# A change to a kernel

A Trainium2 kernel in raw Bass. Each change is traced through the code before it is run; then its result is given, and at the end why.

## The inputs

From the reference program:

~~~python
kernel_name = 'mk_gnn_preln_d1_gnn_r8_5bf8d1'
_drawn_inputs = setup_inputs
def setup_inputs(seed: int=0):
    np.random.seed(seed)
    _w = jnp.asarray
    def _rec_inputs():
        import jax
        import jax.numpy as jnp
        _gk = jax.random.key(seed)
        x = -0.000202 + 1 * jax.random.normal(jax.random.fold_in(_gk, 1), (12500, 128), jnp.float32)
        src = jax.random.randint(jax.random.fold_in(_gk, 2), (400000,), 0, 12500, jnp.int32)
        dst = jnp.minimum((12500 * jax.random.uniform(jax.random.fold_in(_gk, 3), (400000,)) ** 2.0).astype(jnp.int32), 99999)
        _o = jnp.argsort(dst, stable=True)
        src = src[_o]
        dst = dst[_o]
        edge_attr_64 = 0.000155561 + 1.00019 * jax.random.normal(jax.random.fold_in(_gk, 11), (400000, 64), jnp.float32)
        return (x, src, dst, edge_attr_64)
    x, src, dst, edge_attr_64 = _rec_inputs()
    def _L0_gnn_setup():
        import jax, jax.numpy as jnp
        import numpy as np
        N_NODES, N_EDGES = (6250, 75000)
        NODE_DIM, EDGE_DIM = (128, 64)
        H, HD = (4, 32)
        key = jax.random.key(seed)
        k = jax.random.split(key, 6)
        node_features = jax.random.normal(k[0], (N_NODES, NODE_DIM), jnp.float32)
        edge_indices = jax.random.randint(k[1], (2, N_EDGES), 0, N_NODES, jnp.int32)
        edge_features = jax.random.normal(k[2], (N_EDGES, EDGE_DIM), jnp.float32)
        W_node = jax.random.normal(k[3], (H * HD, NODE_DIM), jnp.float32) / np.sqrt(NODE_DIM).astype(np.float32)
        W_edge = jax.random.normal(k[4], (H * HD, EDGE_DIM), jnp.float32) / np.sqrt(EDGE_DIM).astype(np.float32)
        a = jax.random.normal(k[5], (H, 3 * HD), jnp.float32)
        return {'node_features': node_features, 'edge_indices': edge_indices, 'edge_features': edge_features, 'W_node': W_node, 'W_edge': W_edge, 'a': a}
    _L0_gnn_all = _L0_gnn_setup()
    _L0_gnn_in = {k: v for k, v in _L0_gnn_all.items() if k in ('W_node', 'W_edge', 'a')}
    del _L0_gnn_all
    return {'x': x, 'src': src, 'dst': dst, 'edge_attr_64': edge_attr_64, 'L0_gnn_W_node': _L0_gnn_in['W_node'], 'L0_gnn_W_edge': _L0_gnn_in['W_edge'], 'L0_gnn_a': _L0_gnn_in['a']}
def setup_inputs(seed=0):
    import zlib
    import numpy as np
    out = dict(_drawn_inputs(seed))
    spreads = {}
    factors = {}
    for name, (base, spread) in spreads.items():
        noise = np.random.default_rng([zlib.crc32(name.encode()), seed]).standard_normal(out[name].shape)
        drawn = base * np.exp(spread * noise) if base else spread * noise
        out[name] = jnp.asarray(drawn.astype(out[name].dtype))
    for name, factor in factors.items():
        out[name] = (out[name] * factor).astype(out[name].dtype)
    return out
~~~

## The kernel

This version passes the check below. Parts that the changes do not touch are left out, as marked.

~~~python
from contextlib import ExitStack
import concourse.bass as bass
from concourse import mybir
F32 = mybir.dt.float32
BF16 = mybir.dt.bfloat16
I32 = mybir.dt.int32
ALU = mybir.AluOpType
ACT = mybir.ActivationFunctionType
AX_X = mybir.AxisListType.X
P = 128
CHUNK = 25
SLOTS = CHUNK + 1
GROUP = 7
OUT_GROUP = 14
EPS = 1e-5
SLOPE = 0.2
def gnn_kernel(nc, x, src, dst_runs, dst, heads, run_edges, feats, w_node, w_node_t, w_edge, a_cols, out):
    E, N, D = dst.shape[0] * dst.shape[1], out.shape[0], out.shape[1]
    H = 4
    HD = D // H
    FE = w_edge.shape[1]
    RUN = E // P
    T = RUN // CHUNK
    PAIRS = SLOTS // 2
    KT = N // P
    HW = HD + 1
    W = H * HW
    RW = W + H
    HEADS, HEAD = dst.shape
    QT = HEADS // P
    assert HEADS == QT * P and RUN == T * CHUNK and T % 2 == 1 and N == KT * P and KT % (2 * GROUP) == 0
    table = nc.dram_tensor("table", (N, W), F32).ap()
    tgt_table = nc.dram_tensor("tgt_table", (N, H), F32).ap()
    first_edge = nc.dram_tensor("first_edge", (N, 1), I32).ap()
    seeds = nc.dram_tensor("seeds", (E + N, H), F32).ap()
    running = nc.dram_tensor("running", (E + P, RW), F32).ap()
    table_v = table.rearrange("(p k) w -> p k w", p=P)
    tgt_table_v = tgt_table.rearrange("(p k) h -> p (k h)", p=P)
    first_edge_v = first_edge.rearrange("(p k) o -> p (k o)", p=P)
    seeds_v = seeds[0:E, :].rearrange("(p c) h -> p (c h)", p=P)
    running_v = running[0:E, :].rearrange("(p c) w -> p (c w)", p=P)
    x_v = x.rearrange("(p k) d -> p (k d)", p=P)
    out_v = out.rearrange("(p k) d -> p (k d)", p=P)
    with ExitStack() as ctx:
        def sb(name, shape, dt=F32):
            return ctx.enter_context(nc.sbuf_tensor(name, shape, dt))
        def sem(name):
            return ctx.enter_context(nc.semaphore(name))
# ... lines 49 to 54 left out
        ident = sb("ident", [P, P])
# ... lines 56 to 72 left out
        some = sb("some", [P, KT])
        none_n = sb("none_n", [P, KT])
        spare = sb("spare", [P, KT])
        seed_at = sb("seed_at", [P, KT])
        last_at = sb("last_at", [P, KT])
        tgt_all = sb("tgt_all", [P, KT, H])
        seed_idx = sb("seed_idx", [P, 2, GROUP], I32)
        seed_val = sb("seed_val", [P, 2, GROUP, H])
        last_idx = sb("last_idx", [P, 2, OUT_GROUP], I32)
        xg = sb("xg", [P, 2, GROUP, D])
        st = sb("st", [P, GROUP, 6])
        mv = sb("mv", [P, 2, GROUP, 2])
        var = sb("var", [P, GROUP])
        dev = sb("dev", [P, 2, GROUP])
        rstd = sb("rstd", [P, GROUP])
        ht = sb("ht", [P, GROUP * D])
        tab = sb("tab", [P, 2, GROUP, RW])
        re_i = sb("re_i", [P, 5], I32)
        re = sb("re", [P, 5])
# ... lines 92 to 108 left out
        rows = sb("rows", [P, 2, CHUNK, W])
# ... lines 110 to 116 left out
        expd = sb("expd", [P, 2, H, CHUNK])
        fade = sb("fade", [P, 2, H, SLOTS])
        fade_w = sb("fade_w", [P, 2, H, HW, SLOTS])
        terms = sb("terms", [P, H, HW, SLOTS])
        sums = sb("sums", [P, 2, H, HW, SLOTS])
        dump = sb("dump", [P, 2, CHUNK, RW])
        probe_rows = [dump[:, :, :, :].rearrange("p b c w -> p (b c w)")[:, 0:GROUP * HEAD].rearrange("p (i e) -> p i e", e=HEAD),
                      sums[:, :, :, :, :].rearrange("p b h w s -> p (b h w s)")[:, 0:GROUP * HEAD].rearrange("p (i e) -> p i e", e=HEAD)]
        probe_rows = [r.bitcast(I32) for r in probe_rows]
        zeros = fade_w[:, :, :, :, :].rearrange("p b h w s -> p (b h w s)")[:, 0:RUN * H // 2]
        def as_groups(buffer, width):
            return buffer[:, 0:2 * OUT_GROUP * width].rearrange("p (b k w) -> p b k w", b=2, k=OUT_GROUP)
        fin_rows = as_groups(dump[:, :, :, :].rearrange("p b c w -> p (b c w)"), RW)
        x_g = as_groups(rows[:, :, :, :].rearrange("p b c w -> p (b c w)"), D)
        y_g = as_groups(fade_w[:, :, :, :, :].rearrange("p b h w s -> p (b h w s)"), D)
        d1 = sb("d1", [P, OUT_GROUP, H])
        d2 = sb("d2", [P, OUT_GROUP, H])
        fin_top = sb("fin_top", [P, OUT_GROUP, H])
        run_spare_i = sb("run_spare_i", [P, 1], I32)
# ... lines 136 to 141 left out
        tail_s = sb("tail_s", [P, H, HW])
        merged = sb("merged", [P, RW])
        banks = ctx.enter_context(nc.psum_tensor("banks", [P, 8, 512], F32))
        def pair(name):
            return [sem(f"{name}{b}") for b in range(2)]
        heads_in, weights_in, edges_in = sem("heads_in"), sem("weights_in"), sem("edges_in")
        zeros_set, seeds_zeroed = sem("zeros_set"), sem("seeds_zeroed")
        node_iota, ident_zero, ident_set, ones_set, ids_ready = sem("node_iota"), sem("ident_zero"), sem("ident_set"), sem("ones_set"), sem("ids_ready")
        cleared, spread_a, vectors, weights_ready = sem("cleared"), sem("spread_a"), sem("vectors"), sem("weights_ready")
        shifted, held = sem("shifted"), sem("held")
        located, pool_past, dve_past = sem("located"), sem("pool_past"), sem("dve_past")
        heads_moved, compared, pieces_summed, piece_ready, probe_in, probed = sem("heads_moved"), sem("compared"), sem("pieces_summed"), sem("piece_ready"), pair("probe_in"), sem("probed")
        x_in, x_stats, x_aggr, x_var, x_dev, x_rstd, x_normed = pair("x_in"), sem("x_stats"), sem("x_aggr"), sem("x_var"), sem("x_dev"), sem("x_rstd"), sem("x_normed")
        transposed, ht_ready, projected, tab_ready, table_out, tgt_kept = pair("transposed"), sem("ht_ready"), sem("projected"), sem("tab_ready"), pair("table_out"), sem("tgt_kept")
        tgt_out, node_step, nodes_placed, first_out = sem("tgt_out"), sem("node_step"), sem("nodes_placed"), sem("first_out")
        edge_step, tail_diag, tail_spread, same_ready, tail_ready, tail_end_in, tail_step = (
            sem("edge_step"), sem("tail_diag"), sem("tail_spread"), sem("same_ready"), sem("tail_ready"), sem("tail_end_in"), sem("tail_step"))
        run_seed_in, staged, seed_out, seeds_ready = sem("run_seed_in"), sem("staged"), pair("seed_out"), sem("seeds_ready")
        src_in, dstc_in, seed_in, feat_in, rows_in = pair("src_in"), pair("dstc_in"), pair("seed_in"), pair("feat_in"), pair("rows_in")
# ... lines 161 to 173 left out
        block = ctx.enter_context(nc.Block())
        def at_least(eng, s, value):
            if not (isinstance(value, int) and value <= 0):
                eng.wait_ge(s, value)
        def pairwise(eng, n, step, lagging=None, lag=1):
            def both(t, b, before):
                step(t, b, before)
                if lagging and not (isinstance(t, int) and t < lag):
                    if lag == 1:
                        lagging(t - 1, 1 - b, before if b else before - 1)
                    else:
                        lagging(t - 2, b, before - 1)
            peeled = 2 + n % 2
            for t in range(peeled):
                both(t, t % 2, t // 2)
            with eng.Fori(0, (n - peeled) // 2) as j:
                for i in range(2):
                    both(peeled + 2 * j + i, (peeled + i) % 2, (peeled + i) // 2 + j)
            if lagging:
                for t in range(n - lag, n):
                    lagging(t, t % 2, t // 2)
        NG = KT // GROUP
        NO = KT // OUT_GROUP
        assert NG % 2 == 0 and NO % 2 == 1
        @block.sync
        def _(sp):
            sp.dma_start(heads_i[:, :], heads).then_inc(heads_in, 16)
            sp.dma_start(wn[:, :], w_node).then_inc(weights_in, 16)
            sp.dma_start(wc[:, 0:W].rearrange("p (h w) -> p h w", h=H)[:, :, 0:HD],
                         w_node_t.rearrange("p (h w) -> p h w", h=H)).then_inc(weights_in, 16)
            for half in range(2):
                sp.dma_start(we2[:, half, :], w_edge).then_inc(weights_in, 16)
            sp.dma_start(ac[:, :], a_cols).then_inc(weights_in, 16)
            sp.dma_start(re_i[:, :], run_edges).then_inc(edges_in, 16)
            def load_x(g, b, before):
                at_least(sp, transposed[b], before)
                sp.dma_start(xg[:, b, :, :], x_v[:, bass.ds(g * (GROUP * D), GROUP * D)].rearrange("p (k d) -> p k d", k=GROUP)).then_inc(x_in[b], 16)
            def store_rows(g, b, before):
                sp.wait_ge(tab_ready, g + 1)
                sp.dma_start(table_v[:, bass.ds(g * GROUP, GROUP), :], tab[:, b, :, 0:W]).then_inc(table_out[b], 16)
            def load_inputs(t, b):
                sp.dma_start(src_c[:, b, :], src[:, bass.ds(t * CHUNK, CHUNK)]).then_inc(src_in[b], 16)
                sp.dma_start(dst_c[:, b, :], dst_runs[:, bass.ds(t * CHUNK, SLOTS)]).then_inc(dstc_in[b], 16)
                sp.dma_start(feat_c[:, b, :, :].rearrange("p i e -> p (i e)"), feats[bass.ds(t * P, P), :]).then_inc(feat_in[b], 16)
            def load_and_zero(g, b, before):
                load_x(g, b, before)
                if isinstance(g, int) and g == 1:
                    sp.wait_ge(zeros_set, 1)
                    for half in range(2):
                        sp.dma_start(seeds_v[:, half * (RUN * H // 2):(half + 1) * (RUN * H // 2)], zeros).then_inc(seeds_zeroed, 16)
            pairwise(sp, NG, load_and_zero, store_rows, lag=2)
            for b in range(2):
                load_inputs(b, b)
            sp.wait_ge(tgt_kept, NG)
            sp.dma_start(tgt_table_v, tgt_all[:, :, :].rearrange("p k h -> p (k h)")).then_inc(tgt_out, 16)
            sp.wait_ge(located, 1)
            sp.dma_start(fe[0:P - 1, KT:KT + 1], fe[1:P, 0:1]).then_inc(shifted, 16)
            sp.wait_ge(nodes_placed, 1)
            sp.dma_start(first_edge_v, fe_i[:, :]).then_inc(first_out, 16)
            sp.wait_ge(run_seed_in, 16)
            for b in range(2):
                sp.wait_ge(seed_out[b], 16 * GROUP * NG // 2)
            sp.dma_start(seeds_v[:, 0:H], run_seed[:, :]).then_inc(seeds_ready, 16)
            sp.wait_ge(seeds_ready, 16)
            def store_running(t, b, before):
                sp.wait_ge(dump_ready, t + 1)
                sp.dma_start(running_v[:, bass.ds(t * (CHUNK * RW), CHUNK * RW)],
                             dump[:, b, :, :].rearrange("p c w -> p (c w)")).then_inc(dumped[b], 16)
            def load_chunk(t, b, before):
                at_least(sp, terms_ready, t - 1)
                if not isinstance(t, int) or t >= 2:
                    load_inputs(t, b)
                sp.dma_start(seed_c[:, b, :, :], seeds_v[:, bass.ds(t * (CHUNK * H), CHUNK * H)].rearrange("p (c h) -> p c h", h=H)).then_inc(seed_in[b], 16)
            pairwise(sp, T, load_chunk, store_running, lag=2)
            def load_x_again(g, b, before):
                at_least(sp, y_ready, g - 1)
                sp.dma_start(x_g[:, b, :, :], x_v[:, bass.ds(g * (OUT_GROUP * D), OUT_GROUP * D)].rearrange("p (k d) -> p k d", k=OUT_GROUP)).then_inc(xg_in[b], 16)
            def store_y(g, b, before):
                sp.wait_ge(y_ready, g + 1)
                sp.dma_start(out_v[:, bass.ds(g * (OUT_GROUP * D), OUT_GROUP * D)], y_g[:, b, :, :].rearrange("p k d -> p (k d)")).then_inc(y_out[b], 16)
            sp.wait_ge(terms_ready, T)
            pairwise(sp, NO, load_x_again, store_y, lag=2)
# ... lines 256 to 258 left out
        def _(pool):
            def gather(to, rows_of, idx):
                return pool.indirect_dma_start(to, None, rows_of, bass.IndirectOffsetOnAxis(ap=idx, axis=0))
            def scatter(rows_of, idx, values):
                return pool.indirect_dma_start(rows_of, bass.IndirectOffsetOnAxis(ap=idx, axis=0), values, None)
            pool.iota(node_i[:, :], pattern=[[1, KT + 1]], base=0, channel_multiplier=KT).then_inc(node_iota, 1)
            pool.iota(group_i[:, :, :], pattern=[[1, GROUP], [KT, P]], base=0, channel_multiplier=0).then_inc(node_iota, 1)
            pool.iota(run_spare_i[:, :], pattern=[[0, 1]], base=E, channel_multiplier=1).then_inc(node_iota, 1)
            pool.memset(ident[:, :], 0.0).then_inc(ident_zero, 1)
            pool.memset(ones[:, :], 1.0).then_inc(ones_set, 1)
            pool.wait_ge(ident_zero, 1)
            pool.affine_select(out=ident[:, :], in_=ident[:, :], compare_op=ALU.not_equal, fill=1.0, base=0,
                               pattern=[[-1, P]], channel_multiplier=1).then_inc(ident_set, 1)
            pool.memset(zeros, 0.0).then_inc(zeros_set, 1)
            def probe(s, b, before):
                at_least(pool, probed, GROUP * (s - 1))
                pool.wait_ge(piece_ready, s + 1)
                pool.sem_inc(pool_past, 1)
                for i in range(GROUP):
                    gather(probe_rows[b][:, i, :], dst, piece_i[:, b, i:i + 1]).then_inc(probe_in[b], 16)
            pairwise(pool, NG, probe)
            def place_seeds():
                pool.wait_ge(edges_in, 16)
                pool.wait_ge(tgt_out, 16)
                gather(run_seed[:, :], tgt_table, re_i[:, 0:1]).then_inc(run_seed_in, 16)
                pool.wait_ge(seeds_zeroed, 32)
                def scatter_seeds(g, b, before):
                    pool.wait_ge(staged, 2 * g + 2)
                    pool.sem_inc(pool_past, 1)
                    for i in range(GROUP):
                        scatter(seeds, seed_idx[:, b, i:i + 1], seed_val[:, b, i, :]).then_inc(seed_out[b], 16)
                pairwise(pool, NG, scatter_seeds)
                pool.wait_ge(first_out, 16)
                pool.wait_ge(tail_ready, 1)
                gather(tail_end_i[:, :], first_edge, tail_next_i[:, :]).then_inc(tail_end_in, 16)
            for b in range(2):
                pool.wait_ge(table_out[b], 16 * NG // 2)
            def gather_chunk(t, b, before):
                pool.wait_ge(src_in[b], 16 * (before + 1))
                pool.sem_inc(pool_past, 1)
                for c in range(CHUNK):
                    gather(rows[:, b, c, :], table, src_c[:, b, c:c + 1]).then_inc(rows_in[b], 16)
            def gather_and_seed(t, b, before):
                gather_chunk(t, b, before)
                if isinstance(t, int) and t == 0:
                    place_seeds()
# ... lines 305 to 312 left out
            def gather_last(g, b, before):
                pool.wait_ge(last_staged, g + 1)
                at_least(pool, y_ready, g - 1)
                pool.sem_inc(pool_past, 1)
                for i in range(OUT_GROUP):
                    gather(fin_rows[:, b, i, :], running[0:E, :], last_idx[:, b, i:i + 1]).then_inc(fin_in[b], 16)
            pairwise(pool, NO, gather_last)
        @block.tensor
        def _(pe):
            pe.wait_ge(weights_in, 16 * 5)
            pe.wait_ge(spread_a, H)
            pe.matmul(banks[:, 7, 0:2 * H], wn[:, :], ab[:, 0:2, :].rearrange("p j h -> p (j h)"), start=True, stop=True).then_inc(vectors, 1)
            pe.matmul(banks[:, 7, 2 * H:3 * H], we2[:, :, :].rearrange("p a f -> p (a f)"), ab[:, 2, :], start=True, stop=True).then_inc(vectors, 1)
            pe.wait_ge(tail_diag, 1)
            pe.wait_ge(ones_set, 1)
            pe.matmul(banks[:, 6, 0:P], ones[:, :], diag[:, 0, :], start=True, stop=True).then_inc(tail_spread, 1)
            pe.wait_ge(ident_set, 1)
            pe.wait_ge(weights_ready, 3)
            pe.wait_ge(same_ready, 1)
            def sum_pieces(g, b, before):
                pe.wait_ge(compared, g + 1)
                at_least(pe, piece_ready, g)
                for i in range(GROUP):
                    for q in range(QT):
                        last = pe.matmul(banks[:, 7, i:i + 1], past[:, q, i, :], ones_b[:, :], start=(q == 0), stop=(q == QT - 1))
                last.then_inc(pieces_summed, 1)
            def project(g, b, before):
                pe.wait_ge(x_normed, g + 1)
                at_least(pe, ht_ready, 2 * g)
                for i in range(GROUP):
                    last = pe.transpose(banks[:, 2 * b + i // 4, (i % 4) * P:(i % 4 + 1) * P], xg[:, b, i, :], ident[:, :])
                last.then_inc(transposed[b], 1)
                pe.wait_ge(ht_ready, 2 * g + 2)
                at_least(pe, tab_ready, g)
                for i in range(GROUP):
                    last = pe.matmul(banks[:, 4 + i // 3, (i % 3) * RW:(i % 3 + 1) * RW], ht[:, i * P:(i + 1) * P], wc[:, :],
                                     start=True, stop=True)
                last.then_inc(projected, 1)
            pairwise(pe, NG, sum_pieces, project)
            pe.wait_ge(tab_ready, NG)
            def score_chunk(t, b, before):
                pe.wait_ge(feat_in[b], 16 * (before + 1))
                for i in range(PAIRS):
                    last = pe.matmul(banks[:, b, i * 2 * H:(i + 1) * 2 * H], feat_c[:, b, i, :],
                                     wscore[:, :, :].rearrange("p a h -> p (a h)"), start=True, stop=True)
                last.then_inc(scores_ready, 1)
            pairwise(pe, T, score_chunk)
            pe.wait_ge(gmax_diag, 1)
            pe.matmul(banks[:, 2, :], ones[:, :], diag[:, :, :].rearrange("p h q -> p (h q)"), start=True, stop=True).then_inc(gmax_spread, 1)
            pe.wait_ge(tail_scaled, 1)
            pe.matmul(banks[:, 3, 0:W], same[:, :], tail_s[:, :, :].rearrange("p h w -> p (h w)"), start=True, stop=True).then_inc(tail_sums, 1)
        @block.scalar
        def _(act):
            def count_piece(s, b, before):
                act.wait_ge(probe_in[b], 16 * GROUP * (before + 1))
                for i in range(GROUP):
                    at_least(act, probed, s * GROUP + i - 1)
                    act.activation(signs[:, (b + i) % 2, :], probe_rows[b][:, i, :], ACT.Sign, bias=half_id[:, bass.ds(s * GROUP + i, 1)], scale=-1.0,
                                   accum_out=below[:, bass.ds(s * GROUP + i, 1)]).then_inc(probed, 1)
            def deviation(g, b, before):
                act.wait_ge(x_var, g + 1)
                at_least(act, x_rstd, g - 1)
                act.activation(dev[:, b, :], var[:, :], ACT.Sqrt).then_inc(x_dev, 1)
            def relu(g, b, before):
                act.wait_ge(transposed[b], before + 1)
                at_least(act, projected, g)
                flat = banks[:, 2 * b:2 * b + 2, :].rearrange("p a n -> p (a n)")
                act.activation(ht[:, 0:4 * P], flat[:, 0:4 * P], ACT.Relu).then_inc(ht_ready, 1)
                act.activation(ht[:, 4 * P:GROUP * P], flat[:, 4 * P:GROUP * P], ACT.Relu).then_inc(ht_ready, 1)
            def relu_and_count(g, b, before):
                relu(g, b, before)
                count_piece(g, b, before)
            pairwise(act, NG, deviation, relu_and_count)
            act.wait_ge(nodes_placed, 3)
            act.wait_ge(tgt_kept, NG)
            def stage_seeds(g, b, before):
                at_least(act, seed_out[b], 16 * GROUP * before)
                act.activation(seed_idx[:, b, :], seed_at[:, bass.ds(g * GROUP, GROUP)], ACT.Copy).then_inc(staged, 1)
                act.activation(seed_val[:, b, :, :], tgt_all[:, bass.ds(g * GROUP, GROUP), :], ACT.Copy).then_inc(staged, 1)
            pairwise(act, NG, stage_seeds)
            def exps(t, b):
                act.wait_ge(expo_ready, t + 1)
                act.activation(expd[:, :, :, :], expo[:, :, :, :], ACT.Exp).then_inc(exps_ready, 1)
            def widen(t, b):
                act.wait_ge(fade_ready, t + 1)
                at_least(act, summed, t - 1)
                act.activation(fade_w[:, b, :, :, :], fade[:, b, :, None, :].to_broadcast([P, H, HW, SLOTS]), ACT.Copy).then_inc(fade_wide, 1)
            def carry(t, b):
                act.wait_ge(summed, t)
                act.activation(terms[:, :, :, 0], sums[:, 1 - b, :, :, CHUNK], ACT.Copy).then_inc(carried, 1)
            def empty(t, b, before):
                act.wait_ge(summed, t + 1)
                at_least(act, dumped[b], 16 * before)
                act.activation(dump[:, b, :, 0:W].rearrange("p c (h w) -> p h w c", h=H), sums[:, b, :, :, 1:SLOTS], ACT.Copy)
                act.activation(dump[:, b, :, W:RW].rearrange("p c h -> p h c"), top[:, b, :, 1:SLOTS], ACT.Copy).then_inc(dump_ready, 1)
            def weights(t, b, before):
                exps(t, b)
                widen(t, b)
                if not (isinstance(t, int) and t == 0):
                    carry(t, b)
# ... lines 413 to 415 left out
            def stage_last(g, b, before):
                at_least(act, fin_in[b], 16 * OUT_GROUP * before)
                act.activation(last_idx[:, b, :], last_at[:, bass.ds(g * OUT_GROUP, OUT_GROUP)], ACT.Copy).then_inc(last_staged, 1)
            def fin_exps(g, b, before):
                act.wait_ge(fin_exp_in, g + 1)
                act.activation(d1[:, :, :], fin_top[:, :, :], ACT.Exp, scale=-1.0).then_inc(fin_exp, 1)
            pairwise(act, NO, stage_last, fin_exps)
        @block.vector
        def _(dve):
# ... lines 425 to 435 left out
            def compare(s, b, before):
                at_least(dve, heads_moved, s)
                at_least(dve, pieces_summed, s)
                for q in range(QT):
                    last = dve.tensor_scalar(past[:, q, :, :], group_id[:, :, :], head[:, b, q:q + 1], None, ALU.is_gt)
                last.then_inc(compared, 1)
                dve.tensor_scalar(head[:, 1 - b, :], head[:, b, :], -float(GROUP), None, ALU.add).then_inc(heads_moved, 1)
            def find_piece(s, b, before):
                dve.wait_ge(pieces_summed, s + 1)
                at = bass.ds(s * GROUP, GROUP)
                dve.tensor_scalar(piece[:, at], banks[:, 7, 0:GROUP], -1.0, 0.0, ALU.add, ALU.max)
                at_least(dve, probe_in[b], 16 * GROUP * before)
                dve.tensor_scalar(piece_i[:, b, :], banks[:, 7, 0:GROUP], -1.0, 0.0, ALU.add, ALU.max).then_inc(piece_ready, 1)
            dve.wait_ge(cleared, 2)
            dve.wait_ge(weights_in, 16 * 5)
# ... lines 451 to 453 left out
            dve.tensor_copy(wc[:, 0:W].rearrange("p (h w) -> p h w", h=H)[:, :, HD], banks[:, 7, 0:H])
            dve.tensor_copy(wc[:, W:RW], banks[:, 7, H:2 * H]).then_inc(weights_ready, 1)
            for half in range(2):
                dve.tensor_copy(wscore[FE * half:FE * (half + 1), half, :], banks[FE * half:FE * (half + 1), 7, 2 * H:3 * H]).then_inc(weights_ready, 1)
            step = 0
            def link(s, ins):
                nonlocal step
                step += 1
                ins.then_inc(s, 1)
                dve.wait_ge(s, step)
# ... lines 464 to 470 left out
            link(edge_step, dve.tensor_tensor(bt[:, 2:3], bt[:, 0:1], bt[:, 1:2], ALU.mult))
            link(edge_step, dve.tensor_scalar(bt[:, 3:4], bt[:, 2:3], -1.0, 1.0, ALU.mult, ALU.add))
            link(edge_step, dve.tensor_tensor(rep[:, :], bt[:, 3:4], cont[:, :], ALU.mult))
            dve.tensor_scalar(tail_next_i[:, :], re[:, 1:2], 1.0, None, ALU.add).then_inc(tail_ready, 1)
            dve.wait_ge(ident_set, 1)
            dve.tensor_scalar(diag[:, 0, :], ident[:, :], tail_id[:, 0:1], None, ALU.mult).then_inc(tail_diag, 1)
            dve.wait_ge(tail_spread, 1)
            dve.tensor_scalar(same[:, :], banks[:, 6, 0:P], tail_id[:, 0:1], None, ALU.is_equal).then_inc(same_ready, 1)
            def moments(g, b, before):
                dve.wait_ge(x_in[b], 16 * (before + 1))
                at_least(dve, x_normed, g - 1)
                for i in range(GROUP):
                    last = dve.bn_stats(st[:, i, :], xg[:, b, i, :])
                last.then_inc(x_stats, 1)
                dve.wait_ge(x_stats, g + 1)
                dve.sem_inc(dve_past, 1)
                for i in range(GROUP):
                    last = dve.bn_aggr(mv[:, b, i, :], st[:, i, :])
                last.then_inc(x_aggr, 1)
                at_least(dve, x_dev, g)
                dve.wait_ge(x_aggr, g + 1)
                dve.tensor_scalar(var[:, :], mv[:, b, :, 1], EPS, None, ALU.add).then_inc(x_var, 1)
            def normalize(g, b, before):
                dve.wait_ge(x_dev, g + 1)
                dve.reciprocal(rstd[:, :], dev[:, b, :]).then_inc(x_rstd, 1)
                dve.wait_ge(x_rstd, g + 1)
                for i in range(GROUP):
                    last = dve.tensor_scalar(xg[:, b, i, :], xg[:, b, i, :], mv[:, b, i, 0:1], rstd[:, i:i + 1], ALU.subtract, ALU.mult)
                last.then_inc(x_normed, 1)
            def take_rows(g, b, before):
                dve.wait_ge(projected, g + 1)
                at_least(dve, table_out[b], 16 * before)
                dve.tensor_copy(tab[:, b, 0:GROUP - 1, :].rearrange("p (a i) w -> p a (i w)", i=3), banks[:, 4:6, 0:3 * RW])
                dve.tensor_copy(tab[:, b, GROUP - 1, :], banks[:, 6, 0:RW]).then_inc(tab_ready, 1)
                dve.wait_ge(tab_ready, g + 1)
                dve.tensor_scalar(tgt_all[:, bass.ds(g * GROUP, GROUP), :], tab[:, b, :, W:RW], 1.0, None, ALU.mult).then_inc(tgt_kept, 1)
            def find_and_measure(t, b, before):
                compare(t, b, before)
                moments(t, b, before)
                find_piece(t, b, before)
            def normalize_and_take(t, b, before):
                normalize(t, b, before)
                if not (isinstance(t, int) and t == 0):
                    take_rows(t - 1, 1 - b, before if b else before - 1)
            pairwise(dve, NG, find_and_measure, normalize_and_take)
            take_rows(NG - 1, 1, NG // 2 - 1)
            step = 0
            link(node_step, dve.memset(fe[:, KT:KT + 1], float(E)))
            dve.wait_ge(probed, KT)
            link(node_step, dve.tensor_scalar(below[:, :], below[:, :], 0.5, HEAD / 2, ALU.mult, ALU.add))
            dve.scalar_tensor_tensor(fe[:, 0:KT], piece[:, :], float(HEAD), below[:, :], ALU.mult, ALU.add).then_inc(located, 1)
            dve.wait_ge(shifted, 16)
            link(node_step, dve.tensor_tensor(deg[:, :], fe[:, 1:KT + 1], fe[:, 0:KT], ALU.subtract))
            link(node_step, dve.tensor_scalar(some[:, :], deg[:, :], 0.0, None, ALU.is_gt))
            link(node_step, dve.tensor_scalar(none_n[:, :], deg[:, :], -1.0, float(E), ALU.mult, ALU.add))
            link(node_step, dve.tensor_scalar(spare[:, :], node_id[:, 0:KT], float(E), None, ALU.add))
            link(node_step, dve.tensor_tensor(seed_at[:, :], fe[:, 0:KT], spare[:, :], ALU.subtract))
            link(node_step, dve.tensor_tensor(seed_at[:, :], seed_at[:, :], some[:, :], ALU.mult))
            dve.tensor_copy(fe_i[:, :], fe[:, 0:KT]).then_inc(nodes_placed, 1)
            dve.tensor_tensor(seed_at[:, :], seed_at[:, :], spare[:, :], ALU.add).then_inc(nodes_placed, 1)
            dve.tensor_scalar(last_at[:, :], fe[:, 1:KT + 1], -1.0, 0.0, ALU.add, ALU.max).then_inc(nodes_placed, 1)
            dve.memset(keep[:, :, 0], 0.0)
            for b in range(2):
                dve.memset(fade[:, b, :, 0], 0.0)
                dve.memset(top[:, b, :, :], 0.0)
            dve.memset(tgt_s[:, :, CHUNK], 0.0)
            dve.memset(terms[:, :, :, 0], 0.0).then_inc(carries, 1)
            dve.wait_ge(carries, 1)
            def scan(dst_ap, factors, plus, combine):
                return dve.tensor_tensor_scan(dst_ap, factors, plus, 0.0, ALU.mult, combine)
            def flat(ap):
                return ap.rearrange("p h s -> p (h s)")
            def flat4(ap):
                return ap.rearrange("p h w s -> p (h w s)")
            def chunk(t, b, before):
                at_least(dve, summed, t)
                dve.wait_ge(dstc_in[b], 16 * (before + 1))
                dve.tensor_tensor(keep[:, :, 1:SLOTS], dst_c[:, b, None, 1:SLOTS].to_broadcast([P, H, CHUNK]),
                                  dst_c[:, b, None, 0:CHUNK].to_broadcast([P, H, CHUNK]), ALU.is_equal).then_inc(kept, 1)
                dve.wait_ge(seed_in[b], 16 * (before + 1))
                dve.tensor_copy(seed_s[:, :, 0], tgt_s[:, :, CHUNK])
# ... lines 552 to 556 left out
                dve.wait_ge(scores_ready, t + 1)
                dve.tensor_tensor(att[:, :, :], banks[:, b, 0:CHUNK * H].rearrange("p (c h) -> p h c", h=H), tgt_s[:, :, 1:SLOTS], ALU.add).then_inc(added, 1)
                dve.wait_ge(added, t + 1)
                dve.wait_ge(rows_in[b], 16 * CHUNK * (before + 1))
                rows_h = rows[:, b, :, :].rearrange("p c (h w) -> p h w c", h=H)
                dve.tensor_tensor(att[:, :, :], att[:, :, :], rows_h[:, :, HD, :], ALU.add).then_inc(scored, 1)
                dve.wait_ge(scored, t + 1)
                dve.scalar_tensor_tensor(att[:, :, :], att[:, :, :], SLOPE, att[:, :, :], ALU.mult, ALU.max).then_inc(leaked, 1)
                dve.wait_ge(leaked, t + 1)
                dve.tensor_copy(att_s[:, :, 0], top[:, 1 - b, :, CHUNK])
                dve.tensor_scalar(att_s[:, :, 1:SLOTS], att[:, :, :], 0.0, None, ALU.max).then_inc(floored, 1)
                dve.wait_ge(floored, t + 1)
                at_least(dve, dump_ready, t - 1)
                scan(flat(top[:, b, :, :]), flat(keep[:, :, :]), flat(att_s[:, :, :]), ALU.max).then_inc(topped, 1)
                dve.wait_ge(topped, t + 1)
                dve.tensor_tensor(expo[:, 0, :, :], keep[:, :, 1:SLOTS], top[:, b, :, 0:CHUNK], ALU.mult).then_inc(faded, 1)
                dve.tensor_tensor(expo[:, 1, :, :], att[:, :, :], top[:, b, :, 1:SLOTS], ALU.subtract)
                dve.wait_ge(faded, t + 1)
                dve.tensor_tensor(expo[:, 0, :, :], expo[:, 0, :, :], top[:, b, :, 1:SLOTS], ALU.subtract).then_inc(expo_ready, 1)
                dve.memset(rows_h[:, :, HD, :], 1.0)
                dve.wait_ge(exps_ready, t + 1)
                dve.scalar_tensor_tensor(expd[:, 0, :, :], expo[:, 0, :, :], 0.0, expd[:, 0, :, :], ALU.is_ge, ALU.max).then_inc(held, 1)
                dve.wait_ge(held, t + 1)
                dve.scalar_tensor_tensor(fade[:, b, :, 1:SLOTS], expd[:, 0, :, :], 1.0, keep[:, :, 1:SLOTS], ALU.min, ALU.mult).then_inc(fade_ready, 1)
                at_least(dve, summed, t)
                dve.wait_ge(fade_ready, t + 1)
                dve.tensor_tensor(terms[:, :, :, 1:SLOTS], rows_h, expd[:, 1, :, None, :].to_broadcast([P, H, HW, CHUNK]), ALU.mult).then_inc(terms_ready, 1)
                dve.wait_ge(terms_ready, t + 1)
                dve.wait_ge(fade_wide, t + 1)
                at_least(dve, carried, t)
                at_least(dve, dump_ready, t - 1)
                scan(flat4(sums[:, b, :, :, :]), flat4(fade_w[:, b, :, :, :]), flat4(terms[:, :, :, :]), ALU.add).then_inc(summed, 1)
            pairwise(dve, T, chunk)
            dve.wait_ge(tail_end_in, 16)
# ... lines 591 to 595 left out
            dve.wait_ge(topped, T)
            dve.tensor_tensor(diag[:, :, :], ident[:, None, :].to_broadcast([P, H, P]), top[:, 0, :, CHUNK:SLOTS].to_broadcast([P, H, P]), ALU.mult).then_inc(gmax_diag, 1)
            dve.wait_ge(gmax_spread, 1)
            link(tail_step, dve.tensor_tensor(mask4[:, :, :], banks[:, 2, :].rearrange("p (h q) -> p h q", h=H), same[:, None, :].to_broadcast([P, H, P]), ALU.mult))
# ... lines 600 to 602 left out
            dve.tensor_tensor(gd[:, 0, :], top[:, 0, :, CHUNK], merged[:, W:RW], ALU.subtract)
            dve.tensor_tensor(gd[:, 1, :], tail_row[:, W:RW], merged[:, W:RW], ALU.subtract).then_inc(tail_max, 1)
            dve.wait_ge(tail_scale, 1)
            dve.wait_ge(summed, T)
            dve.tensor_tensor(tail_s[:, :, :], sums[:, 0, :, :, CHUNK], ge[:, 0, :, None].to_broadcast([P, H, HW]), ALU.mult).then_inc(tail_scaled, 1)
            row_h = tail_row[:, 0:W].rearrange("p (h w) -> p h w", h=H)
            link(tail_step, dve.tensor_tensor(row_h, row_h, ge[:, 1, :, None].to_broadcast([P, H, HW]), ALU.mult))
            dve.wait_ge(tail_sums, 1)
            dve.tensor_tensor(merged[:, 0:W], banks[:, 3, 0:W], tail_row[:, 0:W], ALU.add).then_inc(merged_ready, 1)
            def finish(g, b, before):
                dve.wait_ge(fin_in[b], 16 * OUT_GROUP * (before + 1))
                fin_h = fin_rows[:, b, :, 0:W].rearrange("p k (h w) -> p k h w", h=H)
                at = bass.ds(g * OUT_GROUP, OUT_GROUP)
                dve.tensor_copy(fin_top[:, :, :], fin_rows[:, b, :, W:RW]).then_inc(fin_exp_in, 1)
                dve.wait_ge(fin_exp, g + 1)
                dve.tensor_tensor(d2[:, :, :], d1[:, :, :], none_n[:, at, None].to_broadcast([P, OUT_GROUP, H]), ALU.mult).then_inc(fin_step, 1)
                dve.wait_ge(fin_step, 4 * g + 1)
                dve.tensor_tensor(d2[:, :, :], d2[:, :, :], fin_h[:, :, :, HD], ALU.add).then_inc(fin_step, 1)
                dve.wait_ge(fin_step, 4 * g + 2)
                dve.reciprocal(d2[:, :, :], d2[:, :, :]).then_inc(fin_step, 1)
                dve.wait_ge(fin_step, 4 * g + 3)
                dve.tensor_tensor(d2[:, :, :], d2[:, :, :], some[:, at, None].to_broadcast([P, OUT_GROUP, H]), ALU.mult).then_inc(fin_step, 1)
                dve.wait_ge(fin_step, 4 * g + 4)
                at_least(dve, y_out[b], 16 * before)
                y_h = y_g[:, b, :, :].rearrange("p k (h w) -> p k h w", h=H)
                dve.tensor_tensor(y_h, fin_h[:, :, :, 0:HD], d2[:, :, :, None].to_broadcast([P, OUT_GROUP, H, HD]), ALU.mult).then_inc(fin_free, 1)
                dve.wait_ge(fin_free, g + 1)
                dve.wait_ge(xg_in[b], 16 * (before + 1))
                dve.tensor_tensor(y_g[:, b, :, :], y_g[:, b, :, :], x_g[:, b, :, :], ALU.add).then_inc(y_ready, 1)
            pairwise(dve, NO, finish)
def kernel(**inputs):
# ... lines 634 to 672 left out
    args = {n: nc.dram_tensor(f"in_{n}", v.shape, mybir.dt.from_np(v.dtype), kind="ExternalInput").ap() for n, v in arrays.items()}
    out = nc.dram_tensor("out", (padded, d), F32, kind="ExternalOutput").ap()
# ... lines 675 to 678 left out
~~~

## The check

Each version is built for the chip and then run in the instruction-level simulator with its race detector on. The run must end, and the outputs must be finite and agree with the reference within bounds. A version can fail by a data race, a semaphore race, a deadlock, NaN or inf, wrong values, a read of memory that it has not written, or a refusal by the build. The simulator fills memory that was never written with NaN and refuses most reads of bytes that still belong to an earlier tile.

## Change 1, to the kernel above

~~~diff
--- before.py
+++ after.py
@@ -79,7 +79,7 @@
         seed_idx = sb("seed_idx", [P, 2, GROUP], I32)
         seed_val = sb("seed_val", [P, 2, GROUP, H])
         last_idx = sb("last_idx", [P, 2, OUT_GROUP], I32)
-        xg = sb("xg", [P, 2, GROUP, D])
+        xn = sb("xn", [P, 2, GROUP, D])
         st = sb("st", [P, GROUP, 6])
         mv = sb("mv", [P, 2, GROUP, 2])
         var = sb("var", [P, GROUP])
@@ -123,7 +123,9 @@
         probe_rows = [dump[:, :, :, :].rearrange("p b c w -> p (b c w)")[:, 0:GROUP * HEAD].rearrange("p (i e) -> p i e", e=HEAD),
                       sums[:, :, :, :, :].rearrange("p b h w s -> p (b h w s)")[:, 0:GROUP * HEAD].rearrange("p (i e) -> p i e", e=HEAD)]
         probe_rows = [r.bitcast(I32) for r in probe_rows]
-        zeros = fade_w[:, :, :, :, :].rearrange("p b h w s -> p (b h w s)")[:, 0:RUN * H // 2]
+        zeros = terms[:, :, :, :].rearrange("p h w s -> p (h w s)")[:, 0:RUN]
+        x_all = [rows[:, :, :, :].rearrange("p b c w -> p (b c w)")[:, 0:KT * D // 2],
+                 fade_w[:, :, :, :, :].rearrange("p b h w s -> p (b h w s)")[:, 0:KT * D // 2]]
         def as_groups(buffer, width):
             return buffer[:, 0:2 * OUT_GROUP * width].rearrange("p (b k w) -> p b k w", b=2, k=OUT_GROUP)
         fin_rows = as_groups(dump[:, :, :, :].rearrange("p b c w -> p (b c w)"), RW)
@@ -148,6 +150,7 @@
         zeros_set, seeds_zeroed = sem("zeros_set"), sem("seeds_zeroed")
         node_iota, ident_zero, ident_set, ones_set, ids_ready = sem("node_iota"), sem("ident_zero"), sem("ident_set"), sem("ones_set"), sem("ids_ready")
         cleared, spread_a, vectors, weights_ready = sem("cleared"), sem("spread_a"), sem("vectors"), sem("weights_ready")
+        x_rest = pair("x_rest")
         shifted, held = sem("shifted"), sem("held")
         located, pool_past, dve_past = sem("located"), sem("pool_past"), sem("dve_past")
         heads_moved, compared, pieces_summed, piece_ready, probe_in, probed = sem("heads_moved"), sem("compared"), sem("pieces_summed"), sem("piece_ready"), pair("probe_in"), sem("probed")
@@ -205,23 +208,19 @@
                 sp.dma_start(we2[:, half, :], w_edge).then_inc(weights_in, 16)
             sp.dma_start(ac[:, :], a_cols).then_inc(weights_in, 16)
             sp.dma_start(re_i[:, :], run_edges).then_inc(edges_in, 16)
-            def load_x(g, b, before):
-                at_least(sp, transposed[b], before)
-                sp.dma_start(xg[:, b, :, :], x_v[:, bass.ds(g * (GROUP * D), GROUP * D)].rearrange("p (k d) -> p k d", k=GROUP)).then_inc(x_in[b], 16)
-            def store_rows(g, b, before):
-                sp.wait_ge(tab_ready, g + 1)
-                sp.dma_start(table_v[:, bass.ds(g * GROUP, GROUP), :], tab[:, b, :, 0:W]).then_inc(table_out[b], 16)
+            x_pairs = x_v.rearrange("p (a b n) -> p b a n", b=2, n=GROUP * D)
+            x_to = [x_all[b].rearrange("p (a n) -> p a n", n=GROUP * D) for b in range(2)]
+            for b in range(2):
+                sp.dma_start(x_to[b][:, 0, :], x_pairs[:, b, 0, :]).then_inc(x_in[b], 16)
+            for b in range(2):
+                sp.dma_start(x_to[b][:, 1:, :], x_pairs[:, b, 1:, :]).then_inc(x_rest[b], 16)
+            sp.wait_ge(zeros_set, 1)
+            for part in range(H):
+                sp.dma_start(seeds_v[:, part * RUN:(part + 1) * RUN], zeros).then_inc(seeds_zeroed, 16)
             def load_inputs(t, b):
                 sp.dma_start(src_c[:, b, :], src[:, bass.ds(t * CHUNK, CHUNK)]).then_inc(src_in[b], 16)
                 sp.dma_start(dst_c[:, b, :], dst_runs[:, bass.ds(t * CHUNK, SLOTS)]).then_inc(dstc_in[b], 16)
                 sp.dma_start(feat_c[:, b, :, :].rearrange("p i e -> p (i e)"), feats[bass.ds(t * P, P), :]).then_inc(feat_in[b], 16)
-            def load_and_zero(g, b, before):
-                load_x(g, b, before)
-                if isinstance(g, int) and g == 1:
-                    sp.wait_ge(zeros_set, 1)
-                    for half in range(2):
-                        sp.dma_start(seeds_v[:, half * (RUN * H // 2):(half + 1) * (RUN * H // 2)], zeros).then_inc(seeds_zeroed, 16)
-            pairwise(sp, NG, load_and_zero, store_rows, lag=2)
             for b in range(2):
                 load_inputs(b, b)
             sp.wait_ge(tgt_kept, NG)
@@ -281,7 +280,7 @@
                 pool.wait_ge(edges_in, 16)
                 pool.wait_ge(tgt_out, 16)
                 gather(run_seed[:, :], tgt_table, re_i[:, 0:1]).then_inc(run_seed_in, 16)
-                pool.wait_ge(seeds_zeroed, 32)
+                pool.wait_ge(seeds_zeroed, 16 * H)
                 def scatter_seeds(g, b, before):
                     pool.wait_ge(staged, 2 * g + 2)
                     pool.sem_inc(pool_past, 1)
@@ -340,7 +339,7 @@
                 pe.wait_ge(x_normed, g + 1)
                 at_least(pe, ht_ready, 2 * g)
                 for i in range(GROUP):
-                    last = pe.transpose(banks[:, 2 * b + i // 4, (i % 4) * P:(i % 4 + 1) * P], xg[:, b, i, :], ident[:, :])
+                    last = pe.transpose(banks[:, 2 * b + i // 4, (i % 4) * P:(i % 4 + 1) * P], xn[:, b, i, :], ident[:, :])
                 last.then_inc(transposed[b], 1)
                 pe.wait_ge(ht_ready, 2 * g + 2)
                 at_least(pe, tab_ready, g)
@@ -379,9 +378,18 @@
                 flat = banks[:, 2 * b:2 * b + 2, :].rearrange("p a n -> p (a n)")
                 act.activation(ht[:, 0:4 * P], flat[:, 0:4 * P], ACT.Relu).then_inc(ht_ready, 1)
                 act.activation(ht[:, 4 * P:GROUP * P], flat[:, 4 * P:GROUP * P], ACT.Relu).then_inc(ht_ready, 1)
+            def take_rows(g, b, before):
+                act.wait_ge(projected, g + 1)
+                at_least(act, table_out[b], 16 * before)
+                act.activation(tab[:, b, 0:GROUP - 1, :].rearrange("p (a i) w -> p a (i w)", i=3), banks[:, 4:6, 0:3 * RW], ACT.Copy)
+                act.activation(tab[:, b, GROUP - 1, :], banks[:, 6, 0:RW], ACT.Copy).then_inc(tab_ready, 1)
+                act.wait_ge(tab_ready, g + 1)
+                act.activation(tgt_all[:, bass.ds(g * GROUP, GROUP), :], tab[:, b, :, W:RW], ACT.Copy).then_inc(tgt_kept, 1)
+                act.dma_start(table_v[:, bass.ds(g * GROUP, GROUP), :], tab[:, b, :, 0:W]).then_inc(table_out[b], 16)
             def relu_and_count(g, b, before):
                 relu(g, b, before)
                 count_piece(g, b, before)
+                take_rows(g, b, before)
             pairwise(act, NG, deviation, relu_and_count)
             act.wait_ge(nodes_placed, 3)
             act.wait_ge(tgt_kept, NG)
@@ -477,10 +485,10 @@
             dve.wait_ge(tail_spread, 1)
             dve.tensor_scalar(same[:, :], banks[:, 6, 0:P], tail_id[:, 0:1], None, ALU.is_equal).then_inc(same_ready, 1)
             def moments(g, b, before):
-                dve.wait_ge(x_in[b], 16 * (before + 1))
+                dve.wait_ge(x_in[b] if isinstance(g, int) and g < 2 else x_rest[b], 16)
                 at_least(dve, x_normed, g - 1)
                 for i in range(GROUP):
-                    last = dve.bn_stats(st[:, i, :], xg[:, b, i, :])
+                    last = dve.bn_stats(st[:, i, :], x_all[b][:, bass.ds(before * (GROUP * D) + i * D, D)])
                 last.then_inc(x_stats, 1)
                 dve.wait_ge(x_stats, g + 1)
                 dve.sem_inc(dve_past, 1)
@@ -492,28 +500,18 @@
                 dve.tensor_scalar(var[:, :], mv[:, b, :, 1], EPS, None, ALU.add).then_inc(x_var, 1)
             def normalize(g, b, before):
                 dve.wait_ge(x_dev, g + 1)
+                at_least(dve, x_normed, g)
                 dve.reciprocal(rstd[:, :], dev[:, b, :]).then_inc(x_rstd, 1)
                 dve.wait_ge(x_rstd, g + 1)
-                for i in range(GROUP):
-                    last = dve.tensor_scalar(xg[:, b, i, :], xg[:, b, i, :], mv[:, b, i, 0:1], rstd[:, i:i + 1], ALU.subtract, ALU.mult)
+                at_least(dve, transposed[b], before)
+                for i in range(GROUP):
+                    last = dve.tensor_scalar(xn[:, b, i, :], x_all[b][:, bass.ds(before * (GROUP * D) + i * D, D)], mv[:, b, i, 0:1], rstd[:, i:i + 1], ALU.subtract, ALU.mult)
                 last.then_inc(x_normed, 1)
-            def take_rows(g, b, before):
-                dve.wait_ge(projected, g + 1)
-                at_least(dve, table_out[b], 16 * before)
-                dve.tensor_copy(tab[:, b, 0:GROUP - 1, :].rearrange("p (a i) w -> p a (i w)", i=3), banks[:, 4:6, 0:3 * RW])
-                dve.tensor_copy(tab[:, b, GROUP - 1, :], banks[:, 6, 0:RW]).then_inc(tab_ready, 1)
-                dve.wait_ge(tab_ready, g + 1)
-                dve.tensor_scalar(tgt_all[:, bass.ds(g * GROUP, GROUP), :], tab[:, b, :, W:RW], 1.0, None, ALU.mult).then_inc(tgt_kept, 1)
             def find_and_measure(t, b, before):
                 compare(t, b, before)
                 moments(t, b, before)
                 find_piece(t, b, before)
-            def normalize_and_take(t, b, before):
-                normalize(t, b, before)
-                if not (isinstance(t, int) and t == 0):
-                    take_rows(t - 1, 1 - b, before if b else before - 1)
-            pairwise(dve, NG, find_and_measure, normalize_and_take)
-            take_rows(NG - 1, 1, NG // 2 - 1)
+            pairwise(dve, NG, find_and_measure, normalize)
             step = 0
             link(node_step, dve.memset(fe[:, KT:KT + 1], float(E)))
             dve.wait_ge(probed, KT)
@@ -534,6 +532,7 @@
                 dve.memset(fade[:, b, :, 0], 0.0)
                 dve.memset(top[:, b, :, :], 0.0)
             dve.memset(tgt_s[:, :, CHUNK], 0.0)
+            dve.wait_ge(seeds_zeroed, 16 * H)
             dve.memset(terms[:, :, :, 0], 0.0).then_inc(carries, 1)
             dve.wait_ge(carries, 1)
             def scan(dst_ap, factors, plus, combine):
~~~

### Trace

1. The hunks in order.
- `xg` becomes `xn`, same shape [P, 2, GROUP, D].
- `zeros` moves from `fade_w` to `terms`. `x_all` aliases `rows` and `fade_w`.
- Semaphore pair `x_rest` is added.
- Sync: the x loads in the loop become four DMAs, zeroing becomes four DMAs, and the `table_v` stores leave. `load_inputs` is now reached earlier.
- Pool: waits for `seeds_zeroed` 64.
- PE: transposes `xn`.
- ACT: gains `take_rows` (reads banks 4-6, writes `tab`, `tgt_all`, stores the table by DMA).
- DVE: `moments` and `normalize` read `x_all`. `normalize` waits on `x_normed` and `transposed[b]`. `take_rows` leaves, and a `seeds_zeroed` wait is added before the `terms` memset.

2. Sizes. E = 400000 gives RUN = 3125 and T = 125. KT = 98 fits 12500 nodes and the assert, so N = 12544, NG = 14, NO = 7. W = 132, RW = 136, GROUP*D = 896.
- `rows` holds 2*25*132 = 6600 floats per partition; `x_all[0]` takes 98*128/2 = 6272.
- `fade_w` holds 2*4*33*26 = 6864; `x_all[1]` takes 6272.
- `terms` holds 4*33*26 = 3432; `zeros` takes 3125.
- `seeds_v` has 12500 columns, and four parts of 3125 fill it exactly.

Every alias is in bounds. Allocation does not grow apart from two semaphores.

3. Does each x block land where it is read? `x_pairs` splits 12544 as a=7, b=2, n=896, so group g = 2a + b. `x_to[b][:, 0, :]` takes group b and `1:` takes the other six blocks. The reader uses `before * (GROUP * D) + i * D` with before = g // 2. Trips: g=0 reads x_all[0][0:896], g=7 (b=1, before 3) starts at 2688, g=13 (b=1, before 6) starts at 5376 and ends at 6272. The addressing agrees. The lagged call in the loop with i=0 is normalize(1+2j, 1, j), and with i=1 it is normalize(2+2j, 0, 1+j); both match g // 2.

4. Are the loads waited for? `peeled = 2 + 14 % 2` = 2, so g = 0 and 1 are ints and wait `x_in[b]` 16. Later g are expressions and wait `x_rest[b]` 16. Each of these semaphores has one DMA, so 16 means all sixteen shares landed, as the Trainium skill's DMA page states for a full increment. `normalize(g)` comes after `moments(g)` on DVE. No unwritten byte is read.

5. `xn` reuse. normalize(2) overwrites xn[:, 0], read by transpose(0). It waits `transposed[0]` >= 1, which transpose(0) posts. For g=3 the wait is `transposed[1]` >= 1; for g=13, 6. In the loop's first trip g=1 waits for 0, which is harmless. PE waits `x_normed` g + 1 before reading. Closed in both directions.

6. `rstd`, `mv`, `st`. Removing `take_rows` puts normalize(13) directly after normalize(12). Could the reciprocal overwrite `rstd` still in use? `at_least(dve, x_normed, g)` demands 13. For `mv[:, b]`, moments(g) waits `x_normed` g-1, meaning normalize(g-2) is done. `st` is rewritten only after `x_aggr` was waited for. `dev[:, b]` is guarded by ACT's `x_rstd` wait.

7. `tab` and `tgt_all` on ACT. Shapes: tab[:, b, 0:6, :] becomes [P, 2, 408], and banks 4:6, 0:408 match. ACT may read PSUM, fp32 out to SBUF is legal, and a DMA may start on the ACT queue. Both copies precede `tab_ready`; ScalarE is strict FIFO by the skill's TensorE page, so the increment on the second covers the first. `act.wait_ge(tab_ready, g + 1)` stands before the read of `tab` and before the DMA. That is a sequencer wait in program order, so the DMA after it is also held. Overwriting tab[:, b] at g+2 waits `table_out[b]` 16*before for the store. The `tgt_all` copy of g has no own wait, but the wait for `tab_ready` g+2 meets a completion behind it in ACT's FIFO.

8. PSUM. PE project(g) waits `tab_ready` >= g before banks 4-6 are rewritten. Bank 6 was also read by DVE for `same`, and PE waits `same_ready`. DVE reads bank 7 while ACT reads 4-6: different banks. Banks 0 and 1 are refilled by score_chunk after `tab_ready` 14, which now follows the last relu on ACT itself. No bank is shared unordered.

9. Cycle of waits? ACT order: deviation(0), deviation(1), relu(0), count(0), take_rows(0), deviation(2), and so on. PE order: sum(0), sum(1), project(0), sum(2), project(1).
- DVE t=0,1 needs pieces_summed 1 and 2 and x_dev 1; all come early. normalize(0) gives x_normed 1.
- PE project(0) transposes, ACT relu(0) gives ht_ready 2, and PE posts projected 1. count(0) needs probe(0), started by piece_ready 1. take_rows(0) then runs.
- DVE t=2 needs x_dev 2 (deviation(1), done) and pieces_summed 3 (sum(2), after project(0)). Its normalize(1) gives x_normed 2.
- project(1) needs tab_ready 1, set before ACT reaches relu(1). DVE t=3 needs x_dev 3: deviation(2) follows take_rows(0) and needs x_var 3 from DVE t=2.
- A middle trip repeats this shifted. At the end project(13) needs tab_ready 13 from take_rows(12), and take_rows(13) closes with tab_ready, tgt_kept 14.

No engine waits for something behind its own wait.

10. `rows` as x storage against the gathers. Pool waits `table_out[b]` 16*14//2 = 112 for both, seven stores of 16 each. Store 12 or 13 follows projected, transposed and x_normed, so every DVE read of `x_all` is over before gather_chunk(0) writes `rows`.

11. `fade_w` as x storage. First rewriting is widen(0) on ACT. By then ACT has waited projected 14, which PE posted after x_normed 14. Closed.

12. `terms` as zeros. Pool memset posts `zeros_set`, Sync waits for it. DVE's first write, `dve.memset(terms[:, :, :, 0], 0.0)`, now follows the wait for 64 = 4*16. Later writes follow on DVE or after `summed`. The pool scatter into `seeds` also waits for 64, and the final store of `run_seed` waits `seed_out`, behind that scatter.

13. Removed waits. Sync no longer waits `transposed` and `tab_ready` before `load_inputs`. The first inputs go to `src_c`, `dst_c` and `feat_c`, whose printed readers wait on their own semaphores. Their declarations are left out and give no ground for a fault. Sync's `tgt_table` store keeps `tgt_kept` 14, now from ACT. DVE's `sums` writes still follow `probed` KT, so the probe alias is safe. chunk and kernel are partly left out; their printed lines show no conflict.

14. Semaphore counts. `table_out[b]` has one DMA in flight at a time by the reuse wait. `seeds_zeroed` is waited only at its total. `tab_ready` and `tgt_kept` still have one incrementing engine each. No ambiguous wait appears.

15. Weighing. No fault was found in data, order or counts. The riskiest access is the gather into `rows` over x still needed, closed by `pool.wait_ge(table_out[b], 16 * NG // 2)`. Next is the DMA of `tab` on ACT's own queue, closed by its `tab_ready` wait. The left-out allocations keep some doubt. The forecast is that the version passes.

Verdict before the run: it passes the check (chance of passing: 80 in 100).

### Result

The version passed the check.

## Why change 1 passed

A near version failed with a data race:

~~~text
RaceCondition: Single-core race (core 0)
WRITE(rstd) without proper synchronization with prior op READ(rstd) which is DVE instruction #448, but this WRITE is only synchronized with DVE instructions through #447.
Prior Instruction I-2239 : DVE TensorScalarPtr wait:S[transposed0]>=R[DVE_tmp_2051] out=[dt.float32@xn_set:[[1792, 128], [1, 128]]] in=[dt.float32@rows_set:R[DVE_tmp_2057][[6600, 128], [1, 128]], dt.float32@mv_set:[[28, 128], [1, 1]], dt.float32@rstd_set:[[7, 128], [1, 1]]] op0=AluOpType.subtract reverse0=False op1=AluOpType.mult reverse1=False apply_transpose=False is_tensor_scalar_addr=False is_scalar_tensor_tensor=False is_tensor_tensor_scan=False negate_second_output=False 
[cut]
~~~

From that version to this one:

~~~diff
--- before.py
+++ after.py
@@ -501,4 +501,5 @@
             def normalize(g, b, before):
                 dve.wait_ge(x_dev, g + 1)
+                at_least(dve, x_normed, g)
                 dve.reciprocal(rstd[:, :], dev[:, b, :]).then_inc(x_rstd, 1)
                 dve.wait_ge(x_rstd, g + 1)
@@ -532,4 +533,5 @@
                 dve.memset(top[:, b, :, :], 0.0)
             dve.memset(tgt_s[:, :, CHUNK], 0.0)
+            dve.wait_ge(seeds_zeroed, 16 * H)
             dve.memset(terms[:, :, :, 0], 0.0).then_inc(carries, 1)
             dve.wait_ge(carries, 1)
~~~

The easiest place to break is the tail of the DVE's `pairwise`, where normalize(13) directly follows normalize(12). Inside the loop, `at_least(dve, x_normed, g - 1)` in `moments` separates two normalizes. At the tail, the old kernel had take_rows(11) between them. Its `dve.wait_ge(tab_ready, g + 1)` waited for DVE copies issued after normalize(12). The change moves `take_rows` to ACT and loses that wait.

`at_least(dve, x_normed, g)` replaces it: with g = 13 it demands every `xn` write of normalize(12) before `reciprocal` rewrites `rstd`.

The near version lacks the line. Its message names a WRITE(rstd) against a read in DVE instruction #448, ordered only through #447. I-2239 carries the `transposed0` wait and a register offset. That fits the first `tensor_scalar` of an even group in the loop, likely g = 12, with #447 the reciprocal covered by the `x_rstd` wait.

The rule comes from the message: a same-engine overwrite on DVE needs a wait or an explicit drain covering the earlier read. The Trainium skill's VectorE page measures only read-after-write as unsafe without a wait, so harm on a chip from this overwrite is unclear.

The near version also lacks `dve.wait_ge(seeds_zeroed, 16 * H)` before the `terms` memset, while the zeroing DMAs may still read `terms`. No run isolates that (not run).

The trace in hindsight. The forecast was right. Step 6 decided it: it saw that "Removing `take_rows` puts normalize(13) directly after normalize(12)" and closed it with the wait for 13. Step 12 closed the second risk, the `terms` memset, with 4*16 = 64. Recounted and correct: 6272 of 6600 and 6864 floats, 3125 of 3432, group offsets 2688 and 5376, and `table_out` 112. The tested waits also hold. 

Step 15 ranked the gather into `rows` as riskiest; the near run shows that the `rstd` tail needed its line too. Step 13 left the unprinted declarations and the left-out parts of chunk and kernel open; the pass settles them for the simulator only.

To carry over. When a block is moved off an engine, check the drained end of a software pipeline separately: a wait inside the removed block may have been the only one between the last two trips that share a single-buffered scratch such as `rstd`. When a DMA source is moved to another buffer, check that buffer's next writer against the DMA's full completion count.
